# A change to a kernel

A Trainium2 kernel in raw Bass. Each change is traced through the code before it is run; then its result is given, and at the end why.

## The inputs

From the reference program:

~~~python
kernel_name = 'mk_decoder_postln_d1_seqx_r8_5c6ec9'
~~~

The reference program's inputs, by name, type and shape:

~~~text
x: float32 [16, 64, 256]
ctx_1024: float32 [16, 64, 128]
L0_attn_Wq: float32 [256, 256]
L0_attn_Wk: float32 [256, 256]
L0_attn_Wv: float32 [256, 256]
L0_attn_Wo: float32 [256, 256]
L0_attn_Wbeta: float32 [256, 16]
L0_attn_ln_w: float32 [16, 16]
L0_attn_ln_b: float32 [16, 16]
L0_attn_Wg1: float32 [256, 16]
L0_attn_Wg2: float32 [16, 256]
L0_attn_norm_w: float32 [256]
L0_xattn_Wq: float32 [256, 2048]
L0_xattn_Wk: float32 [128, 2048]
L0_xattn_Wv: float32 [128, 2048]
L0_xattn_Wo: float32 [2048, 256]
L0_xattn_gq: float32 [128]
L0_xattn_gk: float32 [128]
L0_ffn_w_gate_up: float32 [1408, 256]
L0_ffn_w_down: float32 [256, 704]
~~~

## The kernel

This version passes the check below. Parts that the changes do not touch are left out, as marked.

~~~python
from contextlib import ExitStack
import concourse.bass as bass
from concourse import mybir
F32 = mybir.dt.float32
BF16 = mybir.dt.bfloat16
ALU = mybir.AluOpType
ACT = mybir.ActivationFunctionType
AX = mybir.AxisListType
P = 128
B, T, D = 16, 64, 256
H, DH, C = 16, 16, 16
NCH = T // C
KT = D // P
XH, XD, CD = 16, 128, 128
FF = 704
NT = B * T // P
CW = KT * B * C
G = KT * B
NW1 = 2 * FF // P
NK2 = (FF + P - 1) // P
FFL = FF - (NK2 - 1) * P
FP = FF // 2
ROUND = 12582912.0
# ... lines 24 to 35 stand in the diff
    with stack:
        slab_words = 53200
        stack.enter_context(nc.sbuf_tensor("slab", [P, slab_words], F32))
        base = nc.sbuf_base - slab_words * 4
        cursor = [0]
        at_of = {}
        def place(name, words, dtype=F32, parts=P, over=None):
            n = words if dtype == F32 else words * 2
            if over:
                at_of[name] = at_of[over]
                return nc.alloc_sbuf_tensor_at(name, [parts, n], dtype, offset=base + at_of[over] * 4)
            at_of[name] = cursor[0]
            t = nc.alloc_sbuf_tensor_at(name, [parts, n], dtype, offset=base + cursor[0] * 4)
            cursor[0] += (words + 7) // 8 * 8
            assert cursor[0] <= slab_words, (name, cursor[0])
            return t
        ident = place("ident", P)
# ... lines 53 to 56 left out
        eps_t = place("eps_t", 8)
        mhalf = place("mhalf", 16)
        gqs = place("gqs", 8)
        gks = place("gks", 8)
        ctx2 = place("ctx2", B * CD)
# ... lines 62 to 67 left out
        ogt = place("ogt", KT * B * T)
        kt_at = cursor[0]
        kt = place("kt", XH * B * T)
        after_kt = cursor[0]
        cursor[0] = kt_at
        w1n = place("w1n", NW1 * D)
        w1q = place("w1q", NW1 * D // 2, BF16)
        w2n = place("w2n", KT * FF)
        xwv = place("xwv", XH * XD)
# ... lines 77 to 102 stand in the diff
        wbg = place("wbg", KT * P)
        wg1 = place("wg1", KT * DH)
        wg2 = place("wg2", D)
# ... lines 106 to 112 stand in the diff
        cursor[0] = chain_at
        khR, xc, sq, xh, gw = (place(n, CW) for n in ("khR", "xc", "sq", "xh", "gw"))
        gx = place("gx", CW, over="sq")
        dd = place("dd", CW, over="khR")
        uR = place("uR", CW, over="sq")
        uT = place("uT", CW, over="xc")
        ubt = place("ubt", 2 * CW, over="xh")
        ub = place("ub", 2 * CW)
        st = place("st", 2 * CW)
        sup = place("sup", CW)
        m1, m2, vs, sdc, rs, rn = (place(n, G) for n in ("m1", "m2", "vs", "sdc", "rs", "rn"))
        qhR, oxc, osq, oR = (place(n, CW) for n in ("qhR", "oxc", "osq", "oR"))
        om, ovs, osd, ors = (place(n, G) for n in ("om", "ovs", "osd", "ors"))
        cursor[0] = max(cursor[0], prelim_end)
# ... lines 127 to 143 stand in the diff
        qjunk = place("qjunk", BANK)
        assert cursor[0] <= at_of["xwk"]
        cxp = place("cxp", XH * P)
        gs, sg, us, hh_ = (place(n, FF) for n in ("gs", "sg", "us", "hh"))
        hq = place("hq", FF // 2, BF16)
        assert cursor[0] <= at_of["qbR"]
        cursor[0] = at_of["qbR"]
        qt = place("qt", XH * P)
        pr = place("pr", 2 * XH * T)
        qraw_ss, rq, mx, sm, rsm = (place(n, XH) for n in ("qss", "rq", "mx", "sm", "rsm"))
        assert cursor[0] <= chain_at
# ... lines 155 to 160 stand in the diff
                sems[name] = stack.enter_context(nc.semaphore(name))
            return sems[name]
        def groups(ap, w):
            return ap.rearrange("p (g w) -> p g w", w=w)
        def spread(ap, n, w):
            return ap.rearrange("p (g o) -> p g o", o=1).broadcast_to([P, n, w])
        def per_feature(ap):
            return ap.rearrange("p (a o w) -> p a o w", o=1, w=32).broadcast_to([P, KT, B // 2, 32])
# ... lines 169 to 181 left out
        for kind, by in (("k", "dve"), ("q", "act"), ("v", "dve")):
# ... lines 183 to 185 left out
        for half in range(2):
# ... lines 187 to 203 left out
        index_of = {(k, key): n for n, (k, key, _) in enumerate(jobs)}
# ... lines 205 to 218 left out
        turn_of = {t[:3]: n for n, t in enumerate(turns)}
        def turn_emptied(kind, i, n=0):
            at = turn_of[(kind, i, n)]
            by = turns[at][3]
            return sem("turn_" + by), sum(1 for t in turns[:at + 1] if t[3] == by)
        tps = []
        for i, cur, prev, last2, last3, nxt, nxt2 in pipeline():
            tps += [("pt", i - 1, 0), ("pt", i - 1, 1)] * prev
            tps += [("qt", i, 0), ("qt", i, 1), ("qt", i, 2)] * cur
            tps += [("xqt", i - 2, 0)] * last2
            tps += [("qt", i, 3)] * cur
# ... lines 230 to 242 stand in the diff
            def load(dst, src, name):
                sp.dma_start(dst, src).then_inc(sem("ld_" + name), 16)
            def load_x():
                flat = x.rearrange("b t d -> (b t) d")
                for half in range(2):
                    load(xn[:, half * 4 * D:(half + 1) * 4 * D].rearrange("p (i d) -> p i d", d=D),
                         flat[half * 512:(half + 1) * 512, :].rearrange("(i p) d -> p i d", p=P), "x")
            load_x()
            for t, w, name in ((wk, Wk, "wk"), (wq, Wq, "wq"), (wv, Wv, "wv"), (wbeta, Wbeta, "wb"), (wg1, Wg1, "wg")):
                load(t[:, :].rearrange("p (k n) -> p k n", k=KT), w.rearrange("(k p) n -> p k n", p=P), name)
            load(w1n[:, :].rearrange("p (k n) -> p k n", n=D), w1_in.rearrange("(k p) n -> p k n", p=P), "w1")
            for t, v in ((wR, ln_w.rearrange("h e -> (h e)")), (bR, ln_b.rearrange("h e -> (h e)")), (nwR, norm_w)):
                for j in range(4):
                    src = v.rearrange("(o a j w) -> o j a w", o=1, j=4, w=32)[:, j]
                    load(t[32 * j:32 * j + 32, :].rearrange("p (a w) -> p a w", w=32), src.broadcast_to([32, KT, 32]), "vec")
            load(w2n[:, :].rearrange("p (k n) -> p k n", n=FF), w2_in.rearrange("(k p) n -> p k n", p=P), "w2")
            for half in range(2):
                load(ctx2[half * T:(half + 1) * T, :].rearrange("p (b c) -> p b c", c=CD), ctx_in.rearrange("b s c -> s b c"), "ctx")
            load(xwv[:, :], XWv, "xwv")
            load(xwo[:, :].rearrange("p (h n) -> p h n", n=D), XWo.rearrange("(h p) n -> p h n", p=XD), "xwo")
            load(xwk[:, :], XWk, "xwk")
# ... lines 264 to 276 stand in the diff
        def _(pe):
            mm = nc.tensor.matmul
            def wait(pair):
                pe.wait_ge(*pair)
            def open_job(kind, *key):
                n = index_of[(kind, key)]
# ... lines 283 to 285 left out
            def done(ins):
                ins.then_inc(sem("job_done"), 1)
            pe.wait_ge(sem("consts"), 2)
# ... lines 289 to 299 left out
            for kind, w in (("k", wk), ("q", wq), ("v", wv)):
                pe.wait_ge(sem("ld_w" + kind), 16)
# ... lines 302 to 321 left out
            pe.wait_ge(sem("ld_ctx"), 32)
# ... lines 323 to 351 left out
            wait(emptied_by(index_of[("xwvt", (3,))]))
# ... lines 353 to 358 left out
            wait(emptied_by(index_of[("s1", (2,))]))
            pe.wait_ge(sem("diag_ready"), 2)
            bk = open_job("s2", 0)
            done(mm(bank(bk, D), ones[:, :], diag[:, 0:D], start=True, stop=True))
            pe.wait_ge(sem("w2q_ready"), 1)
            for n in range(2):
                bk = open_job("w2t", n)
                o = bank(bk).bitcast(BF16)
                for t in range(3):
                    k = n * 3 + t
                    w = P if k < NK2 - 1 else FFL
                    for r in range(KT):
# ... lines 371 to 397 stand in the diff
                        yield g, j, slice(32 * j, 32 * j + 32)
            def scores_ttt(c):
                pe.wait_ge(sem("kb_ready"), c + 1)
                if c >= 1:
                    pe.wait_ge(sem("at_ready"), c)
                for h in range(KT):
                    for g, j, part in tiles(h):
                        col = ((c * G + g) * 2 + 1) * C
                        last = mm(ps[part, 4 * BANK + g * C:4 * BANK + (g + 1) * C], kb[part, g * 32:(g + 1) * 32],
                                  kq[part, col:col + C], start=True, stop=True)
# ... lines 408 to 429 left out
            for c in range(NCH):
                for n in KEY_UNITS[c][:FIRST_UNITS[c]]:
                    key_unit(n)
                if c < NCH - 1:
                    scores_ttt(c + 1)
                for n in KEY_UNITS[c][FIRST_UNITS[c]:EARLY_UNITS[c]]:
                    key_unit(n)
                own_terms(c, 0)
                own_terms(c, 1)
                for n in KEY_UNITS[c][EARLY_UNITS[c]:]:
                    key_unit(n)
# ... lines 441 to 448 stand in the diff
                    wait(turn_emptied(*turns[at - 2][:3]))
                return 6 + at % 2
            def turn_done(ins):
                ins.then_inc(sem("turn_done"), 1)
            def q_quarter(i, qn):
                n = 4 * i + qn
                if qn == 0:
# ... lines 456 to 483 left out
            def scores(i):
                pe.wait_ge(sem("tp_evac"), tp_of[("qt", i, 3)] + 1)
                if i >= 1:
                    pe.wait_ge(sem("s_read"), i)
# ... lines 488 to 493 left out
            def context_sum(i, n):
                b2, odd = n // 2, n % 2
                if n == 0:
                    pe.wait_ge(sem("tp_evac"), tp_of[("pt", i, 1)] + 1)
                bk = open_turn("cp", i, n)
                rows = slice(odd * T, odd * T + T)
# ... lines 500 to 542 left out
            def ttt_out(i):
                bk = open_turn("wo", i)
                for k in range(KT):
                    last = mm(bank(bk, D), ogt[:, k * B * T + i * P:k * B * T + (i + 1) * P], wo[:, k * D:(k + 1) * D],
                              start=k == 0, stop=k == KT - 1)
                turn_done(last)
            def x1_transpose(i):
                pe.wait_ge(sem("x1_ready"), i + 1)
                bk = open_tp("x1t", i, 0)
                for k in range(KT):
                    last = nc.tensor.transpose(bank(bk, P, k * P), xn[:, i * D + k * P:i * D + (k + 1) * P], ident[:, :])
# ... lines 554 to 560 stand in the diff
                if last3:
                    ffn_down(i - 3)
                if cur:
                    q_quarter(i, 1)
# ... lines 565 to 602 left out
        def _(act):
            A = nc.scalar.activation
# ... lines 605 to 607 left out
            def emptied(ins):
                ins.then_inc(sem("prep_act"), 1)
            def job_at(kind, *key):
                n = index_of[(kind, key)]
                act.wait_ge(sem("job_done"), n + 1)
# ... lines 613 to 619 left out
            for hh in range(KT):
                for half in range(2):
                    bk = job_at("q", hh, half)
                    o = kq[:, :].rearrange("p (c a b t s) -> p c a t b s", c=NCH, a=KT, b=B, t=2)
                    for c in range(2):
                        ins = A(o[:, half * 2 + c, hh, 1], bank(bk, CW // 2, c * (CW // 2)).rearrange("p (b s) -> p b s", s=C), ACT.Silu)
                    emptied(ins)
            act.wait_ge(sem("k_sumsq"), 1)
            act.wait_ge(sem("consts"), 2)
            A(sd[:, :], ss[:, :], ACT.Sqrt, bias=eps_t[:, 0:1], scale=1.0).then_inc(sem("k_root"), 1)
# ... lines 630 to 632 left out
            for half in range(2):
                bk = job_at("beta", half)
                A(bgt[:, half * BANK:(half + 1) * BANK], bank(bk), ACT.Copy).then_inc(sem("bg_copied"), 1)
# ... lines 636 to 653 left out
            for n in range(4):
# ... lines 655 to 657 left out
                emptied(A(w1t[:, (k * NW1 + lo) * P:(k * NW1 + hi) * P], bank(bk).bitcast(BF16)[:, 0:(hi - lo) * P], ACT.Copy))
            for n in range(8):
                bk = job_at("mvo", n)
                emptied(A(mvo[:, n * BANK:(n + 1) * BANK], bank(bk), ACT.Copy))
            bk = job_at("s2", 0)
            emptied(A(s2[:, :], bank(bk, D), ACT.Copy))
            bk = job_at("w2t", 0)
            emptied(A(w2t[:, 0:3 * D], bank(bk).bitcast(BF16)[:, 0:3 * D], ACT.Copy))
            bk = job_at("w2t", 1)
# ... lines 667 to 691 stand in the diff
            for c in range(NCH):
                units = KEY_UNITS[c]
                key_unit(units[0])
                if c > 0:
                    root_of(vs, sdc, "vs_ready", c, "sd_ready")
                for n in units[1:EARLY_UNITS[c]]:
                    key_unit(n)
                if c > 0:
                    root_of(ovs, osd, "ovs_ready", 2 * c, "osd_ready")
                for n in units[EARLY_UNITS[c]:]:
# ... lines 702 to 716 stand in the diff
                return 6 + at % 2
            def freed(ins):
                ins.then_inc(sem("turn_act"), 1)
            def q_quarter(i, qn):
                n = 4 * i + qn
# ... lines 722 to 724 left out
                if n >= 2:
                    j, m = (i, qn - 2) if qn >= 2 else (i - 1, qn + 2)
                    act.wait_ge(sem("tp_done"), tp_of[("qt", j, m)] + 1)
                if qn == 0 and i >= 1:
                    act.wait_ge(sem("rq_ready"), i)
                for t in range(4):
                    h = qn * 4 + t
                    A(qjunk[:, t * P:(t + 1) * P], bank(n % 2, P, t * P), ACT.Square, accum_out=qraw_ss[:, h:h + 1])
                A(qtok[:, (n % 2) * BANK:(n % 2 + 1) * BANK], bank(n % 2), ACT.Copy).then_inc(sem("q_evac"), 1)
            def tp_out(kind, i, n=0):
                at = tp_of[(kind, i, n)]
                src = bank(2 + at % 2)
                act.wait_ge(sem("tp_done"), at + 1)
# ... lines 738 to 744 stand in the diff
                    ins = A(xqt[:, :], src.bitcast(BF16)[:, 0:KT * P], ACT.Copy)
                elif kind == "hqt":
                    o = src.bitcast(BF16)
                    A(hqt[:, 0:(NK2 - 1) * P], o[:, 0:(NK2 - 1) * P], ACT.Copy)
                    ins = A(hqt[0:FFL, (NK2 - 1) * P:NK2 * P], o[0:FFL, (NK2 - 1) * P:NK2 * P], ACT.Copy)
                else:
                    if i >= 2:
                        act.wait_ge(sem("q_done"), 4 * (i - 2) + 4)
                    ins = A(x1t[:, (i % 2) * D:(i % 2 + 1) * D], src[:, 0:D], ACT.Copy)
                ins.then_inc(sem("tp_evac"), 1)
            def context_out(i, n):
                b2, odd = n // 2, n % 2
# ... lines 757 to 761 left out
            def exp_p(i):
                act.wait_ge(sem("z_ready"), i + 1)
                z = pr[:, (i % 2) * XH * T:(i % 2 + 1) * XH * T]
                A(z, z, ACT.Exp, scale=XD ** -0.5).then_inc(sem("e_ready"), 1)
# ... lines 766 to 805 left out
        def _(dve):
            V = nc.vector
            steps = [0]
            def step(ins):
                steps[0] += 1
                ins.then_inc(sem("dve_step"), 1)
                dve.wait_ge(sem("dve_step"), steps[0])
            def emptied(ins):
                ins.then_inc(sem("prep_dve"), 1)
            def job_at(kind, *key):
                n = index_of[(kind, key)]
                dve.wait_ge(sem("job_done"), n + 1)
                return n % 8
            ffn_weights = {"w1": (w1n, NW1, D, w1q, slice(0, NW1)), "w2": (w2n, KT, FF, w2q, slice(NW1, NW1 + KT))}
            def weights_scale(name):
                src, n, w, q, at = ffn_weights[name]
# ... lines 822 to 824 left out
                V.reciprocal(winv[:, at], wsc[:, at]).then_inc(sem(name + "_scale"), 1)
            def weights_rounded(name):
                src, n, w, q, at = ffn_weights[name]
                dve.wait_ge(sem(name + "_scaled"), 1)
                V.tensor_scalar(q[:, 0:n * w], src[:, 0:n * w], ROUND, ROUND, ALU.add, ALU.subtract).then_inc(sem(name + "q_ready"), 1)
            dve.wait_ge(sem("ld_wb"), 16)
            dve.wait_ge(sem("ld_wg"), 16)
            for k in range(KT):
                o = wbg[:, k * P:(k + 1) * P].rearrange("p (m r a) -> p m r a", r=DH // KT, a=KT)
                V.tensor_copy(o, wbeta[:, k * H:(k + 1) * H].rearrange("p (a m o) -> p m o a", a=KT, o=1)
                              .broadcast_to([P, H // KT, DH // KT, KT])).then_inc(sem("wbg_ready"), 1)
# ... lines 836 to 844 left out
            dve.wait_ge(sem("mask_parts"), 1)
            V.tensor_reduce(mask_h[:, :], kb[:, 0:P].rearrange("p (j w) -> p w j", w=32), AX.X, ALU.add).then_inc(sem("masks"), 1)
            V.tensor_reduce(tri[:, :], kb[:, P:2 * P].rearrange("p (j w) -> p w j", w=C), AX.X, ALU.add).then_inc(sem("masks"), 1)
# ... lines 848 to 854 left out
            V.tensor_reduce(ss[:, :], groups(tmp1[:, :], DH), AX.X, ALU.add).then_inc(sem("k_sumsq"), 1)
# ... lines 856 to 867 left out
            dve.wait_ge(sem("prep_act"), emptied_by(index_of[("beta", (1,))])[1])
            V.transpose(sgR[:, 0:B * T], tmp1[:, 0:B * T]).then_inc(sem("tmp_free"), 1)
            dve.wait_ge(sem("tmp_free"), 1)
            step(V.tensor_scalar(negeta[:, :].rearrange("p (c a m) -> p c a m", c=NCH, a=KT),
                                 sgR[:, 0:B * T].rearrange("p (c m d) -> p c d m", c=NCH, d=DH)[:, :, 0:KT], -2.0, None, ALU.mult))
            weights_rounded("w1")
            dve.wait_ge(sem("prep_dve"), sum(1 for j in jobs if j[2] == "dve"))
            V.tensor_tensor(pR[:, :], kR[:, :], pR[:, :], ALU.subtract).then_inc(sem("kv_rows"), 1)
            weights_scale("w2")
            dve.wait_ge(sem("prep_act"), emptied_by(index_of[("q", (1, 1))])[1])
            V.transpose(qbR[:, :], kq_g[:, 1]).then_inc(sem("q_rows"), 1)
            dve.wait_ge(sem("prep_act"), emptied_by(index_of[("gate", (1, 1))])[1])
            V.transpose(sgR[:, :], tmp1[:, :]).then_inc(sem("g_rows"), 1)
            weights_rounded("w2")
# ... lines 882 to 887 stand in the diff
            def a_masked(c):
                dve.wait_ge(sem("a_done"), c + 1)
                m = tri[:, :].rearrange("p (o s) -> p o s", o=1).broadcast_to([P, G, C])
                V.tensor_tensor(ak_g[:, :, 0:C], groups(bank(4), C), m, ALU.mult).then_inc(sem("at_ready"), 1)
            def half_bank(h, lo, hi):
                return ps[:, h * B * GW:(h + 1) * B * GW].rearrange("p (g w) -> p g w", w=GW)[:, :, lo:hi]
            def half_of(t, h, w):
                return groups(t[:, h * B * w:(h + 1) * B * w], w)
            def chain(c):
                own = slice(c * CW, (c + 1) * CW)
                ne = negeta[:, c * G:(c + 1) * G]
# ... lines 899 to 906 left out
                else:
# ... lines 908 to 914 left out
                    V.tensor_reduce(vs[:, :], groups(sq[:, :], DH), AX.X, ALU.add).then_inc(sem("vs_ready"), 1)
# ... lines 916 to 931 left out
                for h in range(KT):
# ... lines 933 to 936 left out
                    V.transpose(ub[:, h * CW:(h + 1) * CW], ubt[:, h * CW:(h + 1) * CW]).then_inc(sem("ub_ready"), 1)
            def after_own_terms(c, h):
                dve.wait_ge(sem("mg_done"), 2 * c + h + 1)
                V.transpose(half_of(qhR, h, C), half_bank(h, C, 2 * C)).then_inc(sem("qh_read"), 1)
                if c < NCH - 1:
                    own = slice(h * CW, (h + 1) * CW)
                    dve.wait_ge(sem("qh_read"), 2 * c + h + 1)
                    if c == 0:
                        V.transpose(groups(st[:, own], 32), half_bank(h, 2 * C, GW)).then_inc(sem("s_ready"), 1)
                    else:
                        step(V.transpose(groups(sup[:, :], 32), half_bank(h, 2 * C, GW)))
                        V.tensor_tensor(st[:, own], st[:, own], sup[:, :], ALU.add).then_inc(sem("s_ready"), 1)
                        dve.wait_ge(sem("s_ready"), 2 * c + h + 1)
            def mean_square(x):
                step(V.tensor_tensor(osq[:, :], x, x, ALU.mult))
                V.tensor_reduce(ovs[:, :], groups(osq[:, :], DH), AX.X, ALU.add).then_inc(sem("ovs_ready"), 1)
# ... lines 953 to 958 left out
            def out_a2(c):
                dve.wait_ge(sem("osd_ready"), 2 * c + 1)
                V.reciprocal(ors[:, :], osd[:, :]).then_inc(sem("ors_ready"), 1)
            def out_b(c):
# ... lines 963 to 965 left out
                V.reciprocal(ors[:, :], osd[:, :]).then_inc(sem("ors_ready"), 1)
            def out_c(c):
                dve.wait_ge(sem("og_final"), c + 1)
# ... lines 969 to 974 stand in the diff
                chain(c)
                if c >= 1:
                    out_b(c - 1)
                after_own_terms(c, 0)
                if 1 <= c < NCH - 1:
                    out_c(c - 1)
                after_own_terms(c, 1)
# ... lines 982 to 987 stand in the diff
                out_a2(c)
            own = slice((NCH - 1) * CW, NCH * CW)
            dve.wait_ge(sem("q_bias"), NCH)
            dve.wait_ge(sem("ors_ready"), 2 * NCH - 1)
            step(V.tensor_tensor(groups(oR[:, :], DH), groups(oxc[:, :], DH), spread(ors[:, :], G, DH), ALU.mult))
            step(V.tensor_tensor(chunk4(oR[:, :]), chunk4(oR[:, :]), per_feature(wR[:, :]), ALU.mult))
            step(V.tensor_tensor(oR[:, :], oR[:, :], qbR[:, own], ALU.add))
            V.tensor_tensor(oR[:, :], oR[:, :], sgR[:, own], ALU.mult).then_inc(sem("og_ready"), 1)
            out_b(NCH - 1)
            dve.wait_ge(sem("ors_ready"), 2 * NCH)
            step(V.tensor_tensor(groups(oR[:, :], DH), groups(oR[:, :], DH), spread(ors[:, :], G, DH), ALU.mult))
            V.tensor_tensor(chunk4(oR[:, :]), chunk4(oR[:, :]), per_feature(nwR[:, :]), ALU.mult).then_inc(sem("og_final"), 1)
            out_c(NCH - 1)
            def turn(kind, i, n=0):
                at = turn_of[(kind, i, n)]
                dve.wait_ge(sem("turn_done"), at + 1)
                return 6 + at % 2
            def freed(ins, kind, i, n=0):
                ins.then_inc(sem("turn_dve"), 1)
                dve.wait_ge(*turn_emptied(kind, i, n))
            norms = [0]
            def norm_stats(src):
                step(V.bn_stats(st6[:, 0:6], src))
                V.bn_aggr(mv[:, 0:2], st6[:, 0:6]).then_inc(sem("var_ready"), 1)
# ... lines 1012 to 1023 left out
            def x3_out(t):
# ... lines 1025 to 1027 left out
                if t >= 2:
                    dve.wait_ge(sem("stored%d" % (t % 2)), 16 * (t // 2))
                norm_apply(x3[:, (t % 2) * D:(t % 2 + 1) * D], rr[:, :]).then_inc(sem("x3_ready"), 1)
                dve.wait_ge(sem("x3_ready"), t + 1)
            dve.wait_ge(sem("ld_x"), 64)
            for i, cur, prev, last2, last3, nxt, nxt2 in pipeline():
# ... lines 1034 to 1042 left out
                if last2:
                    t = i - 2
                    sc = sx[:, 8 * (t % 3):8 * (t % 3) + 1]
                    for n in range(2):
# ... lines 1047 to 1049 left out
                        V.tensor_tensor(us[:, n * FP:(n + 1) * FP], bank(bk, FP), s1[:, FF + n * FP:FF + (n + 1) * FP], ALU.mult).then_inc(sem("turn_dve"), 1)
# ... lines 1051 to 1054 left out
                if nxt2:
                    norm_apply(xn[:, (i + 2) * D:(i + 3) * D], rr[:, :]).then_inc(sem("x1_ready"), 1)
                    dve.wait_ge(sem("x1_ready"), i + 3)
                if cur:
# ... lines 1059 to 1070 stand in the diff
                    quantise((gs[:, :], hq[:, :]), hh_[:, :], sh_of(i - 2)).then_inc(sem("hq_ready"), 1)
                    if i == NT + 1:
                        x3_out(i - 3)
                if cur:
                    dve.wait_ge(sem("e_ready"), i + 1)
                    step(V.tensor_reduce(sm[:, :], groups(z, T), AX.X, ALU.add))
                    V.reciprocal(rsm[:, :], sm[:, :]).then_inc(sem("rsm_ready"), 1)
                    if i == 0:
                        dve.wait_ge(sem("rsm_ready"), 1)
                        V.tensor_tensor(groups(z, T), groups(z, T), spread(rsm[:, :], XH, T), ALU.mult).then_inc(sem("p_ready"), 1)
                if prev:
# ... lines 1082 to 1089 left out
                    quantise((qf[:, :], xq[:, :]), xo, sx[:, 8 * (t % 3):8 * (t % 3) + 1]).then_inc(sem("xq_ready"), 1)
        @block.gpsimd
        def _(pool):
            GP = nc.gpsimd
            steps = [0]
            def step(ins):
                steps[0] += 1
                ins.then_inc(sem("pool_step"), 1)
                pool.wait_ge(sem("pool_step"), steps[0])
            GP.memset(wg2[:, :], 0.0).then_inc(sem("wg2_zero"), 1)
            GP.memset(ident[:, :], 0.0)
# ... lines 1101 to 1106 stand in the diff
                                 pattern=[[-1, P]], channel_multiplier=1).then_inc(sem("consts"), 1)
            step(GP.memset(kb[:, 0:2 * P], 1.0))
            o = kb[:, 0:P].rearrange("p (j h s) -> p j h s", j=4, h=2)
            step(GP.affine_select(out=o, in_=o, compare_op=ALU.is_ge, fill=0.0, base=0,
                                  pattern=[[-32, 4], [-16, 2], [0, C]], channel_multiplier=1))
            step(GP.affine_select(out=o, in_=o, compare_op=ALU.is_ge, fill=0.0, base=C - 1,
                                  pattern=[[32, 4], [16, 2], [0, C]], channel_multiplier=-1))
            o = kb[:, P:2 * P].rearrange("p (m c) -> p m c", c=C)
            step(GP.affine_select(out=o, in_=o, compare_op=ALU.is_ge, fill=0.0, base=0,
# ... lines 1116 to 1122 stand in the diff
                if c >= 1:
                    pool.wait_ge(sem("a_done"), c)
                    pool.wait_ge(sem("kbr_ready"), c)
                GP.tensor_tensor(kb[:, :].rearrange("p (g h s) -> p g h s", h=2, s=C), block_of(kq_g[:, 0, c * G:(c + 1) * G]), mask4,
                                 ALU.mult).then_inc(sem("kb_ready"), 1)
            idb = ident[:, :].rearrange("p (o w) -> p o w", o=1)
            pool.wait_ge(sem("w1_scale"), 1)
            GP.tensor_tensor(groups(w1n[:, :], D), groups(w1n[:, :], D), spread(winv[:, 0:NW1], NW1, D), ALU.mult)\
                .then_inc(sem("w1_scaled"), 1)
            GP.tensor_tensor(groups(diag[:, :], P), idb.broadcast_to([P, NW1, P]), spread(wsc[:, 0:NW1], NW1, P), ALU.mult)\
# ... lines 1133 to 1137 left out
            def p_rows(c):
                own = slice(c * CW, (c + 1) * CW)
                step(GP.tensor_tensor(chunk4(pR[:, own]), chunk4(pR[:, own]), per_feature(bR[:, :]), ALU.add))
                GP.tensor_tensor(chunk4(pR[:, own]), chunk4(pR[:, own]), per_feature(wR[:, :]), ALU.mult).then_inc(sem("p_rows"), 1)
            p_rows(0)
            pool.wait_ge(sem("w2_scale"), 1)
            GP.tensor_tensor(groups(w2n[:, :], FF), groups(w2n[:, :], FF), spread(winv[:, NW1:NW1 + KT], KT, FF), ALU.mult)\
                .then_inc(sem("w2_scaled"), 1)
            pool.wait_ge(sem("job_done"), index_of[("s1", (2,))] + 1)
            GP.tensor_tensor(groups(diag[:, 0:D], P), idb.broadcast_to([P, KT, P]), spread(wsc[:, NW1:NW1 + KT], KT, P), ALU.mult)\
                .then_inc(sem("diag_ready"), 1)
            for c in range(1, NCH):
                p_rows(c)
            pool.wait_ge(sem("q_rows"), 1)
# ... lines 1152 to 1165 stand in the diff
                if c == 0:
                    pool.wait_ge(sem("q_bias"), NCH)
                    pool.wait_ge(sem("g_rows"), 1)
                step(GP.tensor_tensor(groups(oR[:, :], DH), groups(oxc[:, :], DH), spread(ors[:, :], G, DH), ALU.mult))
                step(GP.tensor_tensor(chunk4(oR[:, :]), chunk4(oR[:, :]), per_feature(wR[:, :]), ALU.mult))
                step(GP.tensor_tensor(oR[:, :], oR[:, :], qbR[:, own], ALU.add))
                GP.tensor_tensor(oR[:, :], oR[:, :], sgR[:, own], ALU.mult).then_inc(sem("og_ready"), 1)
            def out_scaled(c):
                pool.wait_ge(sem("ors_ready"), 2 * c + 2)
                step(GP.tensor_tensor(groups(oR[:, :], DH), groups(oR[:, :], DH), spread(ors[:, :], G, DH), ALU.mult))
                GP.tensor_tensor(chunk4(oR[:, :]), chunk4(oR[:, :]), per_feature(nwR[:, :]), ALU.mult).then_inc(sem("og_final"), 1)
            for c in range(NCH):
                if c < NCH - 1:
# ... lines 1179 to 1193 stand in the diff
                pool.wait_ge(sem("var_ready"), norms[0])
                step(GP.tensor_scalar(rstd[:, 1:2], mv[:, 1:2], LN_EPS, None, ALU.add))
                GP.tensor_tensor(rstd[:, 0:1], rstd[:, 1:2], mhalf[:, 0:1], ALU.pow).then_inc(sem("rstd_ready"), 1)
            pool.wait_ge(sem("o_feat"), NCH)
            for i, cur, prev, last2, last3, nxt, nxt2 in pipeline():
                if last3:
                    inverse_root()
                if cur:
                    z = pr[:, (i % 2) * XH * T:(i % 2 + 1) * XH * T]
                    pool.wait_ge(sem("q_evac"), 4 * i + 4)
                    step(GP.tensor_scalar(rq[:, :], qraw_ss[:, :], 1.0 / XD, RMS_EPS, ALU.mult, ALU.add))
                    GP.tensor_tensor(rq[:, :], rq[:, :], mhalf[:, :], ALU.pow).then_inc(sem("rq_ready"), 1)
                if nxt2:
# ... lines 1207 to 1213 stand in the diff
                if prev:
                    inverse_root()
_INS = ['x', 'ctx_1024', 'L0_attn_Wq', 'L0_attn_Wk', 'L0_attn_Wv', 'L0_attn_Wo', 'L0_attn_Wbeta', 'L0_attn_ln_w', 'L0_attn_ln_b',
        'L0_attn_Wg1', 'L0_attn_Wg2', 'L0_attn_norm_w', 'L0_xattn_Wq', 'L0_xattn_Wk', 'L0_xattn_Wv', 'L0_xattn_Wo',
        'L0_xattn_gq', 'L0_xattn_gk', 'L0_ffn_w_gate_up', 'L0_ffn_w_down']
_OUTS = [((B, T, D), 'float32')]
def kernel(**inputs):
# ... lines 1221 to 1226 left out
    for name in _INS:
        a = _np.ascontiguousarray(inputs[name])
        arrays[f"in_{name}_dram"] = a
        args.append(nc.dram_tensor(f"in_{name}_dram", a.shape, _mybir.dt.from_np(a.dtype), kind="ExternalInput").ap())
    for i, (shape, dtype) in enumerate(_OUTS):
        dt = _mybir.dt.from_np(_np.dtype(dtype))
        args.append(nc.dram_tensor(f"out_{i}_dram", shape, dt, kind="ExternalOutput").ap())
# ... lines 1234 to 1237 left out
~~~

## The check

Each version is built for the chip and then run in the instruction-level simulator with its race detector on. The run must end, and the outputs must be finite and agree with the reference within bounds. A version can fail by a data race, a semaphore race, a deadlock, NaN or inf, wrong values, a read of memory that it has not written, or a refusal by the build. The simulator fills memory that was never written with NaN and refuses most reads of bytes that still belong to an earlier tile. The race detector takes semaphore waits and drains, with what follows from them, as order. Queue order serves between TensorE's matmuls and transposes, except in the row-tile case below; on another engine it does not order a compute instruction's write after an earlier compute instruction's read, whatever the distance. It also counts as data races, when nothing orders them, two engines on one PSUM bank and 32-partition quadrant, reads included; two matmuls from different row tiles of one tiling mode into one bank and quadrant; and two Pool instructions in which different Q7 cores both read or both write the same 16 partitions, the cores being counted from each operand's start partition. A wait on an engine's compute instruction covers its earlier compute instructions. Most reads of SBUF or PSUM bytes last written under another tensor's name are refused, padding included.

## Change 1, to the kernel above

~~~diff
--- before.py
+++ after.py
@@ -24,12 +24,10 @@
 TTT_EPS, RMS_EPS, LN_EPS, Q_EPS = 1e-6, 1e-5, 1e-5, 1e-8
 BANK = 512
 GW = 2 * C + 32
-KEY_BANKS, KEY_LAG = 3, 3
-NKU = 4 * NT
-KEY_UNITS = [range(0, 6), range(6, 13), range(13, 20), range(20, 28)]
-TAIL_SPLIT = (2, 4)
+NKU = 2 * XH
+KEY_UNITS = [range(0, 9), range(9, 17), range(17, 25), range(25, NKU + 1)]
 FIRST_UNITS = [3, 2, 2, 2]
-EARLY_UNITS = [4, 5, 5, 8]
+EARLY_UNITS = [7, 7, 7, 8]
 def decoder_block(nc, x, ctx_in, Wq, Wk, Wv, Wo, Wbeta, ln_w, ln_b, Wg1, Wg2, norm_w,
                   XWq, XWk, XWv, XWo, gq, gk, w1_in, w2_in, out):
     stack = ExitStack()
@@ -77,26 +75,30 @@
         xwo = place("xwo", XH * D)
         assert cursor[0] <= kt_at + 6 * XH * P
         cursor[0] = kt_at + 6 * XH * P
-        pR = place("pR", NCH * CW)
-        ak = place("ak", G * (C + 32))
+        xt = place("xt", KT * B * T)
+        xwvt = place("xwvt", XH * CD)
         assert cursor[0] <= after_kt
-        cursor[0] = after_kt
+        cursor[0] = after_kt - BANK
+        krow0 = place("krow0", BANK)
+        assert cursor[0] == after_kt
+        ak = place("ak", G * (C + 32), over="ctx2")
         ttt_at = cursor[0]
         kq = place("kq", NCH * G * 2 * C)
         xn = place("xn", NT * D, over="kq")
         xwk = place("xwk", XH * XD)
         ctxt = place("ctxt", B * T)
-        kraw = place("kraw", XH * XD)
-        kss = place("kss", XH)
-        krs = place("krs", XH)
-        junk = place("junk", 2 * P, BF16)
+        krow1 = place("krow1", BANK, over="ctxt")
+        pR = place("pR", NCH * CW)
+        onehot = place("onehot", 64)
+        after_hq = at_of["kq"] + NT * D + 2 * KT * P + 3 * BANK + XH * P + 4 * FF + FF // 2
+        cursor[0] = max(cursor[0], (after_hq + 7) // 8 * 8)
+        kinv = place("kinv", P)
         qbR = place("qbR", NCH * CW)
         sgR = place("sgR", NCH * CW)
         negeta = place("negeta", NCH * G)
         wR, bR, w2R, nwR = (place(n, KT * 32) for n in ("wR", "bR", "w2R", "nwR"))
         chain_at = cursor[0]
         kR = place("kR", NCH * CW)
-        xt = place("xt", KT * B * T, over="kraw")
         tmp1 = place("tmp1", NCH * CW, over="ogt")
         wk, wq, wv = (place(n, KT * D) for n in ("wk", "wq", "wv"))
         wbeta = place("wbeta", KT * H)
@@ -106,7 +108,6 @@
         bgt = place("bgt", B * T)
         ss = place("ss", NCH * G)
         sd = place("sd", NCH * G)
-        xwvt = place("xwvt", XH * CD, over="kraw")
         diag = place("diag", NW1 * P)
         w2q = place("w2q", KT * FF // 2, BF16)
         prelim_end = cursor[0]
@@ -127,17 +128,22 @@
         kb = place("kb", 2 * CW)
         wsc = place("wsc", 16)
         winv = place("winv", 16)
+        ksq = place("ksq", 2 * BANK)
+        cursor[0] = at_of["wR"]
+        rr = place("rr", D)
+        assert cursor[0] <= chain_at
         cursor[0] = chain_at
         xwq = place("xwq", KT * XH * XD)
         assert cursor[0] <= at_of["qhR"]
         late = {}
-        for n, w in (("pt", XH * T), ("x2", 3 * D), ("rr", D), ("st6", 8), ("mv", 8), ("rstd", 8), ("am", 8), ("inv", 8),
+        for n, w in (("pt", XH * T), ("x2", 3 * D), ("st6", 8), ("mv", 8), ("rstd", 8), ("am", 8), ("inv", 8),
                      ("sx", 8 * 3), ("sh", 16), ("qf", D), ("yd", D), ("x3", 2 * D)):
             late[n] = place(n, w)
         xq = place("xq", D // 2, BF16)
         xqt = place("xqt", KT * P // 2, BF16)
         hqt = place("hqt", NK2 * P // 2, BF16)
-        pt, x2, rr, st6, mv, rstd, am, inv, sx, sh, qf, yd, x3 = late.values()
+        rkb = place("rkb", 2 * XH * T)
+        pt, x2, st6, mv, rstd, am, inv, sx, sh, qf, yd, x3 = late.values()
         cursor[0] = at_of["kq"] + NT * D
         x1t = place("x1t", 2 * KT * P)
         qtok = place("qtok", 2 * BANK)
@@ -155,6 +161,8 @@
         ps = stack.enter_context(nc.psum_tensor("ps", [P, 8 * BANK], F32))
         def bank(n, w=BANK, at=0):
             return ps[:, n * BANK + at:n * BANK + at + w]
+        kroot = nc.dram_tensor("kroot", [2, B // 2, XH, T], F32).ap()
+        kscale = nc.dram_tensor("kscale", [B, XH * T], F32).ap()
         sems = {}
         def sem(name):
             if name not in sems:
@@ -230,13 +238,6 @@
             tps += [("x1t", i + 1, 0)] * nxt
             tps += [("hqt", i - 2, 0)] * last2
         tp_of = {t: n for n, t in enumerate(tps)}
-        key_turns = []
-        for n in range(NKU + KEY_LAG):
-            if n < NKU:
-                key_turns.append(("project", n))
-            if n >= KEY_LAG:
-                key_turns.append(("transpose", n - KEY_LAG))
-        key_of = {t: n for n, t in enumerate(key_turns)}
         block = stack.enter_context(nc.Block())
         @block.sync
         def _(sp):
@@ -264,13 +265,46 @@
             load(gks[:, 0:1], gk.rearrange("(p o) -> p o", o=1), "gain")
             load(gqs[:, 0:1], gq.rearrange("(p o) -> p o", o=1), "gain")
             load(wo[:, :].rearrange("p (k n) -> p k n", k=KT), Wo.rearrange("(k p) n -> p k n", p=P), "wo")
+            def roots_to_rows(half):
+                sp.wait_ge(sem("k_rooted"), half + 1)
+                krow = (krow0, krow1)[half]
+                for odd in range(2):
+                    at = 64 * half + 32 * odd
+                    sp.dma_start(kroot[half].rearrange("b (r o) t -> o r b t", o=2)[odd],
+                                 krow[at:at + XH // 2, :].rearrange("p (b t) -> p b t", t=T)).then_inc(sem("k_rows_out"), 16)
+                sp.wait_ge(sem("k_rows_out"), 32 * (half + 1))
+                sp.dma_start(kinv[:, half * T:(half + 1) * T], kroot[half].rearrange("b h t -> (b h) t")).then_inc(sem("k_roots_in"), 16)
+            def scales_out(half):
+                sp.wait_ge(sem("k_inverted"), half + 1)
+                sp.dma_start(kscale[half * B // 2:(half + 1) * B // 2, :].rearrange("b (h t) -> (b h) t", t=T),
+                             kinv[:, half * T:(half + 1) * T]).then_inc(sem("k_scales_out"), 16)
+            def scale_rows(i):
+                sp.wait_ge(sem("k_scales_out"), 16 * (i // 4 + 1))
+                if i >= 2:
+                    sp.wait_ge(sem("s_read"), i - 1)
+                for b2 in range(2):
+                    sp.dma_start(rkb[b2 * T:(b2 + 1) * T, (i % 2) * XH * T:(i % 2 + 1) * XH * T],
+                                 kscale[2 * i + b2:2 * i + b2 + 1, :].broadcast_to([T, XH * T])).then_inc(sem("ld_rkb%d" % (i % 2)), 16)
+            roots_to_rows(0)
+            scales_out(0)
+            roots_to_rows(1)
             sp.wait_ge(sem("mg_done"), 2 * NCH)
+            load(xwq[:, :].rearrange("p (k n) -> p k n", k=KT), XWq.rearrange("(k p) n -> p k n", p=P), "xwq")
             load_x()
-            load(xwq[:, :].rearrange("p (k n) -> p k n", k=KT), XWq.rearrange("(k p) n -> p k n", p=P), "xwq")
+            for half in range(2):
+                load(ctx2[half * T:(half + 1) * T, :].rearrange("p (b c) -> p b c", c=CD), ctx_in.rearrange("b s c -> s b c"), "ctx")
+            sp.wait_ge(sem("k_summed"), NKU)
+            scale_rows(0)
+            scale_rows(1)
+            scales_out(1)
             o = out.rearrange("b t d -> (b t) d")
-            for i in range(NT):
-                sp.wait_ge(sem("x3_ready"), i + 1)
-                sp.dma_start(o[i * P:(i + 1) * P, :], x3[:, (i % 2) * D:(i % 2 + 1) * D]).then_inc(sem("stored%d" % (i % 2)), 16)
+            for i in range(NT + 3):
+                if i >= 3:
+                    t = i - 3
+                    sp.wait_ge(sem("x3_ready"), t + 1)
+                    sp.dma_start(o[t * P:(t + 1) * P, :], x3[:, (t % 2) * D:(t % 2 + 1) * D]).then_inc(sem("stored%d" % (t % 2)), 16)
+                if i + 2 < NT:
+                    scale_rows(i + 2)
             sp.wait_ge(sem("stored0"), 16 * (NT // 2))
             sp.wait_ge(sem("stored1"), 16 * (NT // 2))
         @block.tensor
@@ -371,27 +405,25 @@
                         last = nc.tensor.transpose(o[0:w, (t * KT + r) * P:(t * KT + r + 1) * P],
                                                    w2q[:, r * FF + k * P:r * FF + k * P + w], ident_b[:, :])
                 done(last)
-            def key_bank(kind, n):
-                at = key_of[(kind, n)]
-                if at >= KEY_BANKS:
-                    pe.wait_ge(sem("key_emptied"), at - KEY_BANKS + 1)
-                return 5 + at % KEY_BANKS
+            def key_sum(n):
+                half, h = n // XH, n % XH
+                rows = slice(64 * half + 32 * (h % 2), 64 * half + 32 * (h % 2) + 32)
+                pe.wait_ge(sem("k_squared"), n + 1)
+                at = 31 - h // 2
+                mm(bank(5)[rows, :], onehot[:, at:at + 32], ksq[:, (n % 2) * BANK:(n % 2 + 1) * BANK],
+                   start=h < 2, stop=h >= XH - 2).then_inc(sem("k_summed"), 1)
             def key_unit(n):
                 if n == 0:
                     pe.wait_ge(sem("ld_xwk"), 16)
                 if n < NKU:
-                    i, qn = n // 4, n % 4
-                    bk = key_bank("project", n)
-                    mm(bank(bk), ctxt[:, i * P:(i + 1) * P], xwk[:, qn * BANK:(qn + 1) * BANK], start=True, stop=True)\
+                    half, h = n // XH, n % XH
+                    if n >= 2:
+                        pe.wait_ge(sem("key_emptied"), n - 1)
+                    mm(bank(6 + n % 2), xwk[:, h * XD:(h + 1) * XD], ctxt[:, half * BANK:(half + 1) * BANK], start=True, stop=True)\
                         .then_inc(sem("key_done"), 1)
-                m = n - KEY_LAG
-                if m >= 0:
-                    bk = key_bank("transpose", m)
-                    pe.wait_ge(sem("k_scaled"), m + 1)
-                    for t in range(4):
-                        h = m % 4 * 4 + t
-                        last = nc.tensor.transpose(bank(bk, P, t * P), kraw[:, h * XD:(h + 1) * XD], ident[:, :])
-                    last.then_inc(sem("key_done"), 1)
+                if n >= 2 and n % 2 == 0:
+                    key_sum(n - 2)
+                    key_sum(n - 1)
             def tiles(h):
                 for g in range(h * B, (h + 1) * B):
                     for j in range(4):
@@ -441,8 +473,6 @@
                 if c < NCH - 1:
                     state_products(c + 1, 0)
                     state_products(c + 1, 1)
-            for n in range(KEY_UNITS[-1].stop, NKU + KEY_LAG):
-                key_unit(n)
             def open_turn(kind, i, n=0):
                 at = turn_of[(kind, i, n)]
                 if at >= 2:
@@ -554,7 +584,9 @@
                 last.then_inc(sem("tp_done"), 1)
             pe.wait_ge(sem("o_feat"), NCH)
             pe.wait_ge(sem("ld_wo"), 16)
-            pe.wait_ge(sem("key_emptied"), len(key_turns))
+            pe.wait_ge(sem("key_emptied"), NKU)
+            pe.wait_ge(sem("k_rooted"), 2)
+            pe.wait_ge(sem("ld_ctx"), 64)
             for i, cur, prev, last2, last3, nxt, nxt2 in pipeline():
                 if cur:
                     q_quarter(i, 0)
@@ -667,25 +699,27 @@
             A(w2t[:, 3 * D:5 * D], bank(bk).bitcast(BF16)[:, 0:2 * D], ACT.Copy)
             emptied(A(w2t[0:FFL, 5 * D:6 * D], bank(bk)[0:FFL, :].bitcast(BF16)[:, 2 * D:3 * D], ACT.Copy))
             act.wait_ge(sem("ld_gain"), 32)
-            def key_wait(kind, n):
-                at = key_of[(kind, n)]
-                act.wait_ge(sem("key_done"), at + 1)
-                return 5 + at % KEY_BANKS
+            A(gks[:, 1:2], gks[:, 0:1], ACT.Copy, scale=gqs[:, 0:1]).then_inc(sem("gains"), 1)
+            act.wait_ge(sem("gains"), 1)
+            act.wait_ge(sem("consts"), 2)
+            def key_roots(half):
+                act.wait_ge(sem("k_summed"), (half + 1) * XH)
+                rows = slice(64 * half, 64 * half + 64)
+                A((krow0, krow1)[half][rows, :], bank(5)[rows, :], ACT.Sqrt, bias=eps_t[rows, 1:2], scale=1.0 / XD)\
+                    .then_inc(sem("k_rooted"), 1)
             def key_unit(n):
                 if n < NKU:
-                    bk = key_wait("project", n)
-                    if n >= 1:
-                        act.wait_ge(sem("key_emptied"), key_of[("project", n - 1)] + 1)
-                    if n >= 4:
-                        act.wait_ge(sem("key_done"), key_of[("transpose", n - 4)] + 1)
-                    for t in range(4):
-                        h = n % 4 * 4 + t
-                        A(junk[:, t * P:(t + 1) * P], bank(bk, P, t * P), ACT.Square, accum_out=kss[:, h:h + 1])
-                    A(kraw[:, n % 4 * BANK:(n % 4 + 1) * BANK], bank(bk), ACT.Copy).then_inc(sem("key_emptied"), 1)
-                m = n - KEY_LAG
-                if m >= 0:
-                    bk = key_wait("transpose", m)
-                    A(kt[:, m * BANK:(m + 1) * BANK], bank(bk), ACT.Copy, scale=gks[:, 0:1]).then_inc(sem("key_emptied"), 1)
+                    half, h = n // XH, n % XH
+                    act.wait_ge(sem("key_done"), n + 1)
+                    if n >= 2:
+                        act.wait_ge(sem("k_summed"), n - 1)
+                    A(ksq[:, (n % 2) * BANK:(n % 2 + 1) * BANK], bank(6 + n % 2), ACT.Square).then_inc(sem("k_squared"), 1)
+                    if n == XH:
+                        act.wait_ge(sem("k_rows_out"), 32)
+                    o = kt[:, :].rearrange("p (i h t) -> p h i t", h=XH, t=P)[:, h, half * 4:half * 4 + 4]
+                    A(o, bank(6 + n % 2).rearrange("p (i t) -> p i t", t=P), ACT.Copy, scale=gks[:, 1:2]).then_inc(sem("key_emptied"), 1)
+                if n >= XH and n % XH == 0:
+                    key_roots(n // XH - 1)
             def root_of(vs, out, ready, n, done):
                 act.wait_ge(sem(ready), n)
                 A(out[:, :], vs[:, :], ACT.Sqrt, bias=eps_t[:, 0:1], scale=1.0 / DH).then_inc(sem(done), 1)
@@ -702,15 +736,8 @@
                     key_unit(n)
                 if c < NCH - 1:
                     root_of(ovs, osd, "ovs_ready", 2 * c + 1, "osd_ready")
-            rest = range(KEY_UNITS[-1].stop, NKU + KEY_LAG)
-            for n in rest[:TAIL_SPLIT[0]]:
-                key_unit(n)
             root_of(ovs, osd, "ovs_ready", 2 * NCH - 1, "osd_ready")
-            for n in rest[TAIL_SPLIT[0]:TAIL_SPLIT[1]]:
-                key_unit(n)
             root_of(ovs, osd, "ovs_ready", 2 * NCH, "osd_ready")
-            for n in rest[TAIL_SPLIT[1]:]:
-                key_unit(n)
             def turn(kind, i, n=0):
                 at = turn_of[(kind, i, n)]
                 act.wait_ge(sem("turn_done"), at + 1)
@@ -738,7 +765,7 @@
                 if kind == "qt":
                     if n == 0 and i >= 1:
                         act.wait_ge(sem("sc_done"), i)
-                    ins = A(qt[:, n * BANK:(n + 1) * BANK], src, ACT.Copy, scale=gqs[:, 0:1])
+                    ins = A(qt[:, n * BANK:(n + 1) * BANK], src, ACT.Copy)
                 elif kind == "pt":
                     ins = A(pt[:, n * BANK:(n + 1) * BANK], src, ACT.Copy)
                 elif kind == "xqt":
@@ -882,6 +909,8 @@
             ak_g = groups(ak[:, :], C + 32)
             def kb_rows(c):
                 dve.wait_ge(sem("kb_ready"), c + 1)
+                if c == 0:
+                    dve.wait_ge(sem("job_done"), index_of[("ctxt", (1,))] + 1)
                 if c >= 1:
                     dve.wait_ge(sem("mg_done"), 2 * c)
                 V.transpose(ak_g[:, :, C:C + 32], groups(kb[:, :], 32)).then_inc(sem("kbr_ready"), 1)
@@ -969,6 +998,10 @@
                 o = ogt[:, :].rearrange("p (a b c s) -> p c a b s", a=KT, b=B, c=NCH)[:, c]
                 ins = V.transpose(o, oR[:, :])
                 ins.then_inc(sem("o_feat"), 1)
+            def key_scales(half):
+                dve.wait_ge(sem("k_roots_in"), 16 * (half + 1))
+                own = slice(half * T, (half + 1) * T)
+                V.reciprocal(kinv[:, own], kinv[:, own]).then_inc(sem("k_inverted"), 1)
             kb_rows(0)
             a_masked(0)
             for c in range(NCH):
@@ -982,6 +1015,8 @@
                 if c < NCH - 1:
                     kb_rows(c + 1)
                     a_masked(c + 1)
+                if c >= NCH - 2:
+                    key_scales(c - (NCH - 2))
                 out_a(c)
                 if c == NCH - 1:
                     out_c(c - 1)
@@ -1059,12 +1094,15 @@
                     z = pr[:, (i % 2) * XH * T:(i % 2 + 1) * XH * T]
                     s = ps[:, 4 * BANK:6 * BANK]
                     dve.wait_ge(sem("sc_done"), i + 1)
-                    step(V.tensor_reduce(mx[:, :], groups(s, T), AX.X, ALU.max))
+                    dve.wait_ge(sem("ld_rkb%d" % (i % 2)), 32 * (i // 2 + 1))
                     if i >= 2:
                         dve.wait_ge(sem("tp_done"), tp_of[("pt", i - 2, 1)] + 1)
-                    V.tensor_tensor(groups(z, T), groups(s, T), spread(mx[:, :], XH, T), ALU.subtract).then_inc(sem("s_read"), 1)
+                    V.tensor_tensor(z, s, rkb[:, (i % 2) * XH * T:(i % 2 + 1) * XH * T], ALU.mult).then_inc(sem("s_read"), 1)
+                    dve.wait_ge(sem("s_read"), i + 1)
+                    step(V.tensor_reduce(mx[:, :], groups(z, T), AX.X, ALU.max))
+                    V.tensor_tensor(groups(z, T), groups(z, T), spread(mx[:, :], XH, T), ALU.subtract).then_inc(sem("s_shifted"), 1)
                     if i == 0:
-                        dve.wait_ge(sem("s_read"), 1)
+                        dve.wait_ge(sem("s_shifted"), 1)
                         dve.wait_ge(sem("rq_ready"), 1)
                         V.tensor_tensor(groups(z, T), groups(z, T), spread(rq[:, :], XH, T), ALU.mult).then_inc(sem("z_ready"), 1)
                 if last2:
@@ -1101,6 +1139,7 @@
             GP.memset(ident_b[:, :], 0.0)
             GP.memset(ones[:, :], 1.0)
             GP.memset(mhalf[:, :], -0.5)
+            GP.memset(eps_t[:, 1:2], RMS_EPS)
             step(GP.memset(eps_t[:, 0:1], TTT_EPS))
             for m in (ident, ident_b):
                 GP.affine_select(out=m[:, :], in_=m[:, :], compare_op=ALU.not_equal, fill=1.0, base=0,
@@ -1116,7 +1155,8 @@
                                   pattern=[[-16, 8], [0, C]], channel_multiplier=1))
             step(GP.affine_select(out=o, in_=o, compare_op=ALU.is_ge, fill=0.0, base=0,
                                   pattern=[[16, 8], [1, C]], channel_multiplier=-1))
-            GP.memset(junk[:, 0:1], 0.0).then_inc(sem("mask_parts"), 1)
+            step(GP.memset(onehot[:, :], 0.0))
+            GP.memset(onehot[:, 31:32], 1.0).then_inc(sem("mask_parts"), 1)
             pool.wait_ge(sem("ld_vec"), 16 * 12)
             step(GP.tensor_tensor(w2R[:, :], wR[:, :], wR[:, :], ALU.mult))
             def k_blocks(c):
@@ -1152,14 +1192,6 @@
             for c in range(NCH):
                 own = slice(c * CW, (c + 1) * CW)
                 GP.tensor_tensor(chunk4(qbR[:, own]), chunk4(qbR[:, own]), per_feature(bR[:, :]), ALU.add).then_inc(sem("q_bias"), 1)
-            def k_scale(n):
-                own = slice(n % 4 * BANK, (n % 4 + 1) * BANK)
-                head = slice(n % 4 * 4, (n % 4 + 1) * 4)
-                pool.wait_ge(sem("key_emptied"), key_of[("project", n)] + 1)
-                step(GP.tensor_scalar(krs[:, head], kss[:, head], 1.0 / XD, RMS_EPS, ALU.mult, ALU.add))
-                step(GP.tensor_tensor(krs[:, head], krs[:, head], mhalf[:, 0:4], ALU.pow))
-                GP.tensor_tensor(groups(kraw[:, own], XD), groups(kraw[:, own], XD), spread(krs[:, head], 4, XD), ALU.mult)\
-                    .then_inc(sem("k_scaled"), 1)
             def out_gated(c):
                 own = slice(c * CW, (c + 1) * CW)
                 pool.wait_ge(sem("ors_ready"), 2 * c + 1)
@@ -1179,15 +1211,8 @@
                     k_blocks(c + 1)
                 if c >= 1:
                     out_gated(c - 1)
-                for n in KEY_UNITS[c][:EARLY_UNITS[c]]:
-                    k_scale(n)
                 if c >= 1:
                     out_scaled(c - 1)
-                for n in KEY_UNITS[c][EARLY_UNITS[c]:]:
-                    k_scale(n)
-            rest = range(KEY_UNITS[-1].stop, NKU)
-            for n in rest:
-                k_scale(n)
             norms = [0]
             def inverse_root():
                 norms[0] += 1
@@ -1207,7 +1232,7 @@
                     inverse_root()
                 if cur and i > 0:
                     pool.wait_ge(sem("rq_ready"), i + 1)
-                    pool.wait_ge(sem("s_read"), i + 1)
+                    pool.wait_ge(sem("s_shifted"), i + 1)
                     GP.tensor_tensor(groups(z, T), groups(z, T), spread(rq[:, :], XH, T), ALU.mult).then_inc(sem("z_ready"), 1)
                     pool.wait_ge(sem("rsm_ready"), i + 1)
                     GP.tensor_tensor(groups(z, T), groups(z, T), spread(rsm[:, :], XH, T), ALU.mult).then_inc(sem("p_ready"), 1)
~~~

### Trace

1. The hunks in order.
- Constants: NKU = 2*16 = 32. KEY_UNITS are 0..8, 9..16, 17..24, 25..32. EARLY_UNITS are 7,7,7,8.
- Layout: xt and xwvt go under kt, krow0 takes the last 512 words of kt's range, and ak lies over ctx2. krow1 lies over ctxt. pR, onehot and kinv move or are new.
- ksq is added, rr moves to wR, and rkb is added. DRAM tensors kroot and kscale are added, and key_turns is removed.
- SP: roots_to_rows, scales_out and scale_rows, a ctx2 reload, and an output loop with scale_rows.
- PE: key_sum into bank 5, projections into banks 6 and 7, and new waits before the pipeline.
- ACT: gain product, key_roots, and key_unit with ksq, kt and the semaphores k_squared, key_emptied and k_rooted. The tail units are gone.
- DVE: kb_rows(0) waits for ctxt's job, key_scales is added, and z is built from rkb.
- Pool: memsets of eps_t column 1 and onehot, k_scale removed, s_shifted waits.

2. Unit coverage. PE and ACT both walk 9+8+8+8 = 33 units, n = 0..32. The loops take `[:EARLY_UNITS[c]]` and the rest, so none is left for the removed tails. Units 0..31 project and unit 32 only sums. Sums come in pairs at even n: n=2 gives 0,1; n=16 gives 14,15; n=32 gives 30,31. k_summed ends at 32.

3. Layout arithmetic. kt has 16*16*64 = 16384 words. The limit before xt is 12288, and 12288+2048+2048 = 16384, so `cursor[0] <= after_kt` holds exactly. krow0 starts at 15872 and ends at 16384, which meets the equality assert. The late tiles on kq take 2048+512+1024+512 = 4096, exactly up to xwk. after_hq is kq + 9312, while pR and onehot end at kq + 9280, so qbR lies above hq. qt, pr and the five small tiles take 4176 words, below wR at 4224 past qbR, where rr sits. The slab total cannot be formed from the printed lines.

4. Is key_sum's operand right? `at = 31 - h // 2` runs 31..24 and column 31 is one, so the one lands in output row h//2. The output is 32 rows at 64*half + 32*(h%2). `start=h < 2` opens each quadrant once. PSUM's zero region on trn2 is the bank on the written quadrants, as the Trainium skill's PSUM page says, so even and odd heads do not clear each other. K is 128 for all, hence there are no different row tiles. key_roots(0) reads partitions 0..63 of bank 5 while half 1 sums write 64..127: different quadrants, no collision.

5. ksq and bank reuse. ACT unit n waits `k_summed >= n - 1`, which covers sum n-2, the last reader of slot n%2. PE unit n waits `key_emptied >= n - 1`, which covers unit n-2 in bank 6+n%2. For n=2, PE projects, waits k_squared 1 and sums 0; it waits k_squared 2 and sums 1. ACT unit 2 needs key_done 3 and k_summed 1. No cycle arises there.

6. Do the chunk boundaries block? PE's first units of chunk 1 are 9 and 10; unit 10 sums 8 and 9 and needs k_squared 10. ACT issues `key_unit(units[0])`, unit 9, before root_of(vs), so it is supplied. Chunk 2 needs 17 squared and chunk 3 needs 25 squared, both units[0] as well. The boundaries hold.

7. Unit 16 is the first of half 1 and the last of chunk 1. On PE, key_unit(16) comes after own_terms: it waits key_emptied 15, projects into bank 6, and then runs key_sum(14) and key_sum(15). The latter needs k_squared 16, from ACT unit 15. k_summed reaches 16.

8. On ACT, key_unit(16) follows root_of(ovs) with ovs_ready 2. It waits key_done 17 and k_summed 15, and both come. It issues the Square, making k_squared 17. Then comes `if n == XH: act.wait_ge(sem("k_rows_out"), 32)`. Who raises k_rows_out? Only roots_to_rows on SP, with two DMAs of 16 each for half 0, so 32 needs both.

9. Those DMAs stand behind `sp.wait_ge(sem("k_rooted"), half + 1)`, here 1. The only increment of k_rooted is in key_roots, whose Sqrt ends with `.then_inc(sem("k_rooted"), 1)`. key_roots(0) is called from `if n >= XH and n % XH == 0: key_roots(n // XH - 1)`. For n=16 this stands below the k_rows_out wait, in the same ACT stream. No n below 16 satisfies the condition, so it was not issued earlier. The value of k_rooted at ACT's wait is 0.

10. Could ACT pass its own wait? The skill's PSUM page describes ScalarE's queue as strict FIFO, and a wait in its instruction stream stops all later ones. The Sqrt cannot run first. ACT waits for SP's DMAs, SP waits for ACT's Sqrt, and the cycle depends on no timing.

11. The spread of the stall: ACT never reaches chunk 2, so key_emptied stays at 16. PE unit 17 waits `key_emptied >= 16`, which is met, but unit 18 needs 17 and stops. DVE then lacks root_of results, and SP never reaches scale_rows.

12. Could another fault be met before unit 16? ak over ctx2: DVE waits job_done of ctxt(1) before writing, and the reload waits mg_done 8. onehot is written by Pool before k_blocks raises kb_ready, though the lines between scores_ttt(0) and the loop are left out. eps_t column 1 precedes the first consts increment, and ACT waits consts 2. gks column 1 is written, raised as gains and waited for before use. The new bias, `eps_t[rows, 1:2]`, is a [64,1] operand on the same partitions as the data. krow0's write would come only after the stall.

13. Shapes for the build: krow[at:at+8] viewed [8,8,64] matches kroot[half] split by o to [8,8,64]. kroot[half] as (b h) t is [128,64], as is kinv's half. kscale's half, (b h) t, is [128,64], and the broadcast row is [64,1024] against rkb's [64,1024]. Nothing here refuses.

14. Later places, briefly. rkb waits s_read i-1 before slot reuse and uses one semaphore per slot. z takes one PSUM tensor input and one SBUF input. The Pool waits moved to s_shifted match DVE's increments. These would hold but are not reached.

15. Weighing: the circular wait at ACT unit 16 (k_rows_out needs k_rooted, which is issued after it) is certain on every schedule, and no earlier fault shows in the printed lines. The forecast is that the simulation stops with the engines waiting on each other.

Verdict before the run: it deadlocks (chance of passing: 2 in 100).

### Result

The version deadlocked.

~~~text
DeadlockException: Deadlock detected!
simulate(): machine quiescent with 34 timeline(s) still parked — deadlock:
  core 0 I-1455: parked on SemWait { wait: SyncWait { sync_type: semaphore, id: 142, ant_name: Some("key_emptied"), wait_mode: sem_ge_imm, wait_value: Some(17), wait_reg: None }, receive_overhead_ns: 29 }
  core 0 I-203: parked on SemWait { wait: SyncWait { sync_type: semaphore, id: 115, ant_name: Some("k_rooted"), wait_mode: sem_ge_imm, wait_value: Some(1), wait_reg: None }, receive_overhead_ns: 0 }
  core 0 I-3414: parked on SemWait { wait: SyncWait { sync_type: semaphore, id: 116, ant_name: Some("k_rows_out"), wait_mode: sem_ge_imm, wait_value: Some(32), wait_reg: None }, receive_overhead_ns: 8 }
  core 0 I-4239: parked on SemWait { wait: SyncWait { sync_type: semaphore, id: 168, ant_name: Some("osd_ready"), wait_mode: sem_ge_imm, wait_value: Some(3), wait_reg: None }, receive_overhead_ns: 7 }
[cut]
~~~

## Trying a fix

Steps 8 to 10 found this fault. In the message, I-3414 is ACT parked on k_rows_out for 32, and I-203 is SP parked on k_rooted for 1. I-1455 is PE unit 18, parked on key_emptied for 17.

~~~diff
--- before.py
+++ after.py
@@ -715,5 +715,5 @@
                         act.wait_ge(sem("k_summed"), n - 1)
                     A(ksq[:, (n % 2) * BANK:(n % 2 + 1) * BANK], bank(6 + n % 2), ACT.Square).then_inc(sem("k_squared"), 1)
-                    if n == XH:
+                    if n == XH + 1:
                         act.wait_ge(sem("k_rows_out"), 32)
                     o = kt[:, :].rearrange("p (i h t) -> p h i t", h=XH, t=P)[:, h, half * 4:half * 4 + 4]
~~~

Unit 16 now finishes its copy and issues key_roots(0) before ACT waits in unit 17, so SP can send both row DMAs. The wait still protects krow0: it is words 15872 to 16383 of kt's range, and half 1 first writes there at head 12, unit 28. Unit 16 writes below it. The new risk is what the deadlock hid: the root round trip, the second half, and rkb over kb and ksq. Their printed waits and counts appear to close. Chance of passing: 83 in 100.

The patched version passed the check.

The pass confirms that the cycle is gone and that nothing it hid fails the check; the patched version was not run on a chip. The patch cures the fault and keeps the whole change. By the `kt` arithmetic its wait stands earlier than `krow0` needs: the copy of unit 17 and all that follows it in ACT's stream up to unit 27 also wait for the row DMAs. The half 1 round trip has no such wait on ACT, so no other place needs mending.

## Why change 1 failed

The rule is that a wait holds back everything behind it in its own stream, so the instruction that starts a round trip must be issued before the wait for its return. It is carried by the code's order and the message. Before the change the key units had no round trip through SP. A chip would hang too (not run): the Trainium skill's page on debugging hangs names unsatisfiable semaphore waits as a cause.

The trace in hindsight. The forecast was right, by the real cause. Steps 8 and 9 decided it. Step 11 also matches the message on where `key_emptied` stops. Recounted, these hold: 16\*16\*64 = 16384, the 9280 and 9312 offsets, 4176 and 4224, and the unit ranges. The printed Pool order puts `onehot`'s writes before `kb_ready`; step 12 rested on left-out lines only for PE's `scores_ttt(0)`, whose wait on `kb_ready` comes before its first `key_sum`. The first result settles that no fault stopped the run before unit 16. The patched version bears out the layout, the shapes and the later waits of steps 3, 13 and 14, as far as the check reaches. The trace did not ask which unit first writes `krow0`'s words, and that count bounds how late the wait may stand.

To carry over. When a change adds a round trip between two engines' streams, check that the instruction which starts the trip is issued before the wait for its return. Place a wait that guards an overlaid buffer by computing the first loop trip that overwrites it.
